# Dense graph attention over four heads, with residual addition and layer normalisation

A Trainium2 kernel in Tile, and a series of changes to it. Each change is traced through the code, then its result is given.

The fast path takes 32 row blocks, loads each block's 4096 adjacency columns into a rotating `adj_t` tile, and finds the leading entry of each row on VectorE from 64 segment maxima. GpSimd gathers the x row at the leading column, TensorE transposes it and multiplies it by the mean of the four head weights in PSUM, and ScalarE and VectorE normalise the sum with x inside `hold`, from which it is stored. A bound made of row norms and head-vector norms tests that every leading entry wins by enough for the softmax to be one-hot. Blocks with a row that fails the test are recomputed by `general`, which does the full softmax. Tile derives the waits between engines and DMAs from the tile accesses in code order, and the `bufs` counts limit how many tiles of a tag are live.

## The reference

~~~python
import numpy as np
import jax
import jax.numpy as jnp
def _softmax(x, axis=-1):
    return jax.nn.softmax(x, axis=axis)
def _gelu(x):
    return jax.nn.gelu(x, approximate=True)
def _silu(x):
    return jax.nn.silu(x)
def _sigmoid(x):
    return jax.nn.sigmoid(x)
def _layernorm(x, axis=-1, eps=1e-5):
    m = jnp.mean(x, axis=axis, keepdims=True)
    v = jnp.var(x, axis=axis, keepdims=True)
    return (x - m) / jnp.sqrt(v + eps)
def _scatter_add(tgt, idx, src, axis=0):
    return tgt.at[idx].add(src)
def _segment_sum(src, seg, n):
    return jax.ops.segment_sum(src, seg, n)
kernel_name = 'mk_adj_resnorm_d1_adj_512_30ed13'
def setup_inputs(seed: int = 0):
    np.random.seed(seed)
    _w = jnp.asarray
    def _rec_inputs():
        import jax
        import jax.numpy as jnp
        _gk = jax.random.key(seed)
        x = -0.0002928 + 1 * jax.random.normal(jax.random.fold_in(_gk, 1), (4096, 512), jnp.float32)
        _w = (1.0 + jnp.arange(4096, dtype=jnp.float32)) ** -0.5
        _w = _w / _w.mean()
        _pij = jnp.clip(0.00390625 * _w[:, None] * _w[None, :], 0.0, 1.0)
        _a = jax.random.uniform(jax.random.fold_in(_gk, 2), (4096, 4096)) < _pij
        _a = jnp.logical_or(_a, jnp.eye(4096, dtype=bool))
        _af = _a.astype(jnp.float32)
        _af = _af * jax.random.uniform(jax.random.fold_in(_gk, 3), (4096, 4096), jnp.float32, 0.05, 1e+09)
        adj = _af
        return x, adj
    x, adj = _rec_inputs()
    def _L0_gnn_setup():
        import jax, jax.numpy as jnp
        import numpy as np
        N_HEADS = 4
        N_HIDDEN = 512
        SLOPE = 0.01
        NEG = -1000000000.0
        key = jax.random.key(seed)
        k1, k2, k3, k4 = jax.random.split(key, 4)
        N, F_IN = (8192, 512)
        h = jax.random.normal(k1, (N, F_IN), dtype=jnp.float32)
        W = jax.random.normal(k2, (F_IN, N_HIDDEN * N_HEADS), dtype=jnp.float32) * 0.05
        a = jax.random.normal(k3, (N_HEADS, 2 * N_HIDDEN, 1), dtype=jnp.float32) * 0.05
        adj_mat = jnp.where(jax.random.uniform(k4, (N, N)) < 0.01, 0.0, NEG).astype(jnp.float32)
        return {'h': h, 'adj_mat': adj_mat, 'W': W, 'a': a}
    _L0_gnn_all = _L0_gnn_setup()
    _L0_gnn_in = {k: v for k, v in _L0_gnn_all.items() if k in ('W', 'a', )}
    del _L0_gnn_all
    return {
        "x": x,
        "adj": adj,
        "L0_gnn_W": _L0_gnn_in["W"],
        "L0_gnn_a": _L0_gnn_in["a"],
    }
def reference(x, adj, L0_gnn_W, L0_gnn_a):
    import jax
    import jax.numpy as jnp
    def _L0_gnn_ref(h, adj_mat, W, a):
        import jax, jax.numpy as jnp
        import numpy as np
        N_HEADS = 4
        N_HIDDEN = 512
        SLOPE = 0.01
        NEG = -1000000000.0
        N = h.shape[0]
        ht = (h @ W).reshape(N, N_HEADS, N_HIDDEN).transpose(1, 0, 2)
        a_src = a[:, :N_HIDDEN, 0]
        a_dst = a[:, N_HIDDEN:, 0]
        src = jnp.einsum('hnd,hd->hn', ht, a_src)
        dst = jnp.einsum('hnd,hd->hn', ht, a_dst)
        e = jax.nn.leaky_relu(src[:, :, None] + dst[:, None, :], SLOPE) + adj_mat[None]
        att = jax.nn.softmax(e, axis=-1)
        h_prime = jnp.einsum('hij,hjd->hid', att, ht)
        return h_prime.mean(axis=0)
    x = _layernorm(x + _L0_gnn_ref(x, adj, L0_gnn_W, L0_gnn_a), axis=-1)
    return x
~~~

## The kernel

This version passes the check below.

~~~python
from contextlib import ExitStack
import concourse.bass as bass
import concourse.tile as tile
from concourse import mybir
from concourse.bass import ds, ts
from concourse.masks import make_identity
from concourse._compat import with_exitstack
F32 = mybir.dt.float32
U32 = mybir.dt.uint32
I32 = mybir.dt.int32
AF = mybir.ActivationFunctionType
OP = mybir.AluOpType
AX = mybir.AxisListType
SLOPE = 0.01
EPS = 1e-5
LOWEST = -3.4028234663852886e38
P = 128
C = 512
E = 64
@with_exitstack
def gat_resnorm_kernel(
    ctx: ExitStack,
    tc: tile.TileContext,
    x: bass.AP,
    adj: bass.AP,
    W: bass.AP,
    a: bass.AP,
    out: bass.AP,
):
    nc = tc.nc
    N, D = x.shape
    H = a.shape[0]
    KB = D // P
    NB = N // P
    ctx.enter_context(tc.manual_schedule())
    keep = ctx.enter_context(tc.tile_pool(name="keep", bufs=1))
    ident = keep.tile([P, P], F32, name="ident")
    v = keep.tile([P, KB, 2 * H], F32, name="v")
    n_bad = keep.tile([1, NB], I32, name="n_bad")
    any_bad = keep.tile([1, 1], I32, name="any_bad")
    leading_rows(tc, x, adj, W, a, out, ident, v, n_bad, any_bad)
    flag = nc.values_load(any_bad[0:1, 0:1], min_val=0, max_val=N)
    with tc.If(flag > 0, preferred_fallthrough_block=False):
        general(tc, x, adj, W, out, ident, v, n_bad)
@with_exitstack
def leading_rows(ctx, tc, x, adj, W, a, out, ident, v, n_bad, any_bad):
    nc = tc.nc
    N, D = x.shape
    H = a.shape[0]
    KB, NB, S = D // P, N // P, N // E
    AHEAD = 5
    Q = 4
    PIECES = 4
    LATE = NB - Q
    once = ctx.enter_context(tc.tile_pool(name="once", bufs=1))
    adj_pool = ctx.enter_context(tc.tile_pool(name="adj_pool", bufs=AHEAD + 1))
    small = ctx.enter_context(tc.tile_pool(name="small", bufs=5))
    rows = ctx.enter_context(tc.tile_pool(name="rows", bufs=2))
    psum = ctx.enter_context(tc.tile_pool(name="psum", bufs=4, space=bass.MemoryType.PSUM))
    adj_rows = adj.rearrange("(p nb) m -> nb p m", nb=NB)
    adj_segs = adj.rearrange("n (s e) -> (n s) e", e=E)
    x_rows = x.rearrange("(p nb) d -> p nb d", nb=NB)
    out_rows = out.rearrange("(p nb) d -> p nb d", nb=NB)
    w_blocks = W.rearrange("(kb p) (h d) -> p kb h d", p=P, h=H)
    hold = once.tile([P, NB, D], F32, name="hold")
    w_at = NB - KB * H
    w_sum = once.tile([P, KB, D], F32, name="w_sum")
    a_rows = once.tile([2 * H, D], F32, name="a_rows")
    adj_t = {}
    def pieces(ib):
        return PIECES if ib in (0, LATE, NB - 1) else 2 if ib > LATE else 1
    def load_adj(ib):
        if 0 <= ib < NB:
            t = adj_t[ib] = adj_pool.tile([P, N], F32, name="adj_t")
            n = pieces(ib)
            for k in range(n):
                nc.sync.dma_start(t[:, ts(k, N // n)], adj_rows[ib][:, ts(k, N // n)])
    def load_x(lo, n):
        nc.sync.dma_start(hold[:, ds(lo, n), :], x_rows[:, ds(lo, n), :])
    def load_w(kb):
        nc.sync.dma_start(hold[:, ds(w_at + kb * H, H), :], w_blocks[:, kb])
    load_adj(0)
    for s in range(2):
        nc.scalar.dma_start(a_rows[ts(s, H), :], a[:, ts(s, D), :].rearrange("h d o -> h (d o)"))
    for kb in range(KB):
        load_w(kb)
        load_adj(kb + 1)
    load_x(0, Q)
    for ib in range(KB + 1, AHEAD):
        load_adj(ib)
    make_identity(nc, ident)
    first = once.tile([P, NB], U32, name="first")
    nc.gpsimd.iota(first, pattern=[[S, NB]], base=0, channel_multiplier=NB * S)
    ones = once.tile([P, P], F32, name="ones")
    nc.gpsimd.memset(ones, 1.0)
    width = once.tile([P, 1], U32, name="width")
    nc.gpsimd.iota(width, pattern=[[0, 1]], base=E, channel_multiplier=0)
    power = once.tile([P, 2], F32, name="power")
    nc.gpsimd.memset(power, -0.5)
    eps = once.tile([P, 1], F32, name="eps")
    nc.gpsimd.memset(eps, EPS)
    top = once.tile([P, NB, 8], F32, name="top")
    inner = once.tile([P, NB, 8], F32, name="inner")
    xx = once.tile([P, NB], F32, name="xx")
    nm = once.tile([P, NB], F32, name="nm")
    sd = once.tile([P, NB], F32, name="sd")
    lead_by = once.tile([P, 1], F32, name="lead_by")
    seg_of, at_of, lead_of, y_t, yt_of, o_ps = {}, {}, {}, {}, {}, {}
    def segment_maxima(ib, lo, hi):
        if lo == 0:
            seg_of[ib] = small.tile([P, S], F32, name="seg")
        n = max(pieces(ib), 2)
        for k in range(lo * n // PIECES, hi * n // PIECES):
            nc.vector.tensor_reduce(
                seg_of[ib][:, ts(k, S // n)],
                adj_t[ib][:, ts(k, N // n)].rearrange("p (s e) -> p s e", e=E), axis=AX.X, op=OP.max,
            )
    def find_segment(ib):
        seg = seg_of.pop(ib)
        nc.vector.max(out=top[:, ib, :], in_=seg)
        at = small.tile([P, 8], U32, name="at")
        nc.vector.max_index(at, top[:, ib, :], seg)
        row = small.tile([P, 1], U32, name="row")
        nc.gpsimd.tensor_tensor(row, at[:, 0:1], first[:, ib : ib + 1], op=OP.add)
        lead = small.tile([P, E], F32, name="lead", bufs=2 * Q + 1)
        nc.gpsimd.indirect_dma_start(
            out=lead, out_offset=None, in_=adj_segs,
            in_offset=bass.IndirectOffsetOnAxis(ap=row[:, :1], axis=0),
        )
        start = at_of[ib] = small.tile([P, 1], U32, name="start")
        nc.gpsimd.tensor_tensor(start, at[:, 0:1], width, op=OP.mult)
        lead_of[ib] = lead
    def gather_rows(ib, col):
        y = y_t[ib] = rows.tile([P, D], F32, name="y", bufs=4)
        nc.gpsimd.indirect_dma_start(
            out=y, out_offset=None, in_=x,
            in_offset=bass.IndirectOffsetOnAxis(ap=col[:, :1], axis=0),
        )
    def find_inner(ib):
        nc.vector.max(out=inner[:, ib, :], in_=lead_of[ib])
    def find_column(ib):
        if ib < LATE - Q:
            find_inner(ib)
        within = small.tile([P, 8], U32, name="within")
        nc.vector.max_index(within, top[:, ib, :], lead_of[ib])
        col = small.tile([P, 1], U32, name="col")
        nc.gpsimd.tensor_tensor(col, at_of.pop(ib), within[:, 0:1], op=OP.add)
        gather_rows(ib, col)
    def find_column_in_row(ib):
        col = small.tile([P, 8], U32, name="col")
        nc.vector.max_index(col, top[:, ib, :], adj_t[ib])
        gather_rows(ib, col)
    def turn(ib):
        y = y_t.pop(ib)
        tp = psum.tile([P, KB, P], F32, name="tp", bufs=2)
        for kb in range(KB):
            nc.tensor.transpose(tp[:, kb, :], y[:, ts(kb, P)], ident)
        yt = yt_of[ib] = rows.tile([P, KB, P], F32, name="yt")
        nc.scalar.copy(yt, tp)
    def residual(ib):
        o_ps[ib] = psum.tile([P, D], F32, name="o")
        nc.tensor.matmul(o_ps[ib], ident, hold[:, ib, :], start=True, stop=False)
    def products(ib, lo=0, hi=KB):
        start = ib not in o_ps
        if start:
            o_ps[ib] = psum.tile([P, D], F32, name="o")
        for kb in range(lo, hi):
            nc.tensor.matmul(
                o_ps[ib], yt_of[ib][:, kb, :], w_sum[:, kb, :],
                start=(start and kb == 0), stop=(kb == KB - 1),
            )
    def row_norm(ib):
        sq = rows.tile([P, D], F32, name="sq")
        nc.scalar.activation(sq, hold[:, ib, :], AF.Square, accum_out=xx[:, ib : ib + 1])
    def stats(ib):
        o, i = o_ps[ib], slice(ib, ib + 1)
        sq = rows.tile([P, D], F32, name="sq")
        nc.scalar.activation(sq, o, AF.Identity, scale=-1.0 / D, accum_out=nm[:, i])
        sq = rows.tile([P, D], F32, name="sq")
        nc.scalar.activation(sq, o, AF.Square, bias=nm[:, i], accum_out=sd[:, i])
    def rstd(i):
        nc.gpsimd.tensor_scalar(sd[:, i], sd[:, i], 1.0 / D, EPS, op0=OP.mult, op1=OP.add)
        nc.gpsimd.tensor_tensor(sd[:, i], sd[:, i], power[:, : i.stop - i.start], op=OP.pow)
        nc.gpsimd.tensor_mul(nm[:, i], nm[:, i], sd[:, i])
    def finish(ib):
        i = slice(ib, ib + 1)
        nc.scalar.activation(hold[:, ib, :], o_ps.pop(ib), AF.Identity, bias=nm[:, i], scale=sd[:, i])
    def finish_last(ib, residual):
        o = o_ps.pop(ib)
        if residual:
            nc.vector.tensor_add(hold[:, ib, :], o, hold[:, ib, :])
            o = hold[:, ib, :]
        st = small.tile([P, nc.vector.BN_STATS_DIM], F32, name="st", bufs=2)
        nc.vector.bn_stats(st, o)
        mv = small.tile([P, nc.vector.BN_AGGR_DIM], F32, name="mv", bufs=2)
        nc.vector.bn_aggr(mv, st)
        r = small.tile([P, 1], F32, name="r", bufs=2)
        nc.scalar.activation(r, mv[:, 1:2], AF.Sqrt, bias=eps)
        nc.vector.reciprocal(r, r)
        nc.vector.tensor_scalar(hold[:, ib, :], o, mv[:, 0:1], r, op0=OP.subtract, op1=OP.mult)
    def store(queue, lo, n):
        queue.dma_start(out_rows[:, ds(lo, n), :], hold[:, ds(lo, n), :])
    def mean_of_heads(kb):
        o = psum.tile([P, D], F32, name="o")
        for h in range(H):
            nc.tensor.matmul(o, ident, hold[:, w_at + kb * H + h, :], start=(h == 0), stop=(h == H - 1))
        nc.scalar.activation(w_sum[:, kb, :], o, AF.Copy, scale=1.0 / H)
    at_d = once.tile([P, KB, 2 * H], F32, name="at_d")
    vn = once.tile([P, 1], F32, name="vn")
    pv = psum.tile([P, KB, 2 * H], F32, name="pv", bufs=1)
    def turn_a():
        tp = psum.tile([P, KB, P], F32, name="tp", bufs=2)
        for k in range(KB):
            nc.tensor.transpose(tp[:, k, : 2 * H], a_rows[:, ts(k, P)], ident[: 2 * H, : 2 * H])
        nc.scalar.copy(at_d, tp[:, :, : 2 * H])
    def turn_w(kb, h):
        tp = psum.tile([P, KB, P], F32, name="tp", bufs=2)
        for k in range(KB):
            nc.tensor.transpose(tp[:, k, :], hold[:, w_at + kb * H + h, ts(k, P)], ident)
        wt = rows.tile([P, KB, P], F32, name="wt")
        nc.scalar.copy(wt, tp)
        return wt
    def head_vector(kb, h, wt):
        for k in range(KB):
            nc.tensor.matmul(
                pv[:, kb, h : 2 * H : H], wt[:, k, :], at_d[:, k, h : 2 * H : H],
                start=(k == 0), stop=(k == KB - 1),
            )
    def head_norms():
        nc.vector.tensor_copy(v, pv)
        vv = once.tile([P, KB, 2 * H], F32, name="vv")
        nc.vector.tensor_mul(vv, v, v)
        pn = psum.tile([P, KB, 2 * H], F32, name="px", bufs=1)
        nc.tensor.matmul(pn, ones, vv, start=True, stop=True)
        n2 = once.tile([P, 2 * H], F32, name="n2")
        nc.vector.tensor_reduce(n2, pn.rearrange("p k c -> p c k"), axis=AX.X, op=OP.add)
        nc.scalar.activation(n2, n2, AF.Sqrt)
        both = once.tile([P, H], F32, name="both")
        nc.vector.tensor_add(both, n2[:, :H], n2[:, H:])
        nc.vector.tensor_reduce(vn, both, axis=AX.X, op=OP.max)
    xg = once.tile([1, 1], F32, name="xg")
    of_bound = {}
    def bound(part):
        if part == 0:
            xm = once.tile([P, 1], F32, name="xm")
            nc.vector.tensor_reduce(xm, xx, axis=AX.X, op=OP.max)
            px = of_bound[0] = psum.tile([1, P], F32, name="px", bufs=1)
            nc.tensor.transpose(px, xm, ident)
        elif part == 1:
            nc.vector.tensor_reduce(xg, of_bound[0], axis=AX.X, op=OP.max)
            nc.scalar.activation(xg, xg, AF.Sqrt)
            pb = of_bound[1] = psum.tile([P, 1], F32, name="px", bufs=1)
            nc.tensor.matmul(pb, ones[0:1, :], xg, start=True, stop=True)
        else:
            nc.vector.tensor_mul(lead_by, of_bound[1], vn)
            nc.vector.tensor_scalar(lead_by, lead_by, 1.05, 110.0, op0=OP.mult, op1=OP.add)
    gap = once.tile([P, NB], F32, name="gap")
    def test():
        a1 = top[:, :, 0]
        nc.vector.tensor_tensor(gap, top[:, :, 1], inner[:, :, 1], op=OP.max)
        size = once.tile([P, NB], F32, name="size")
        nc.vector.scalar_tensor_tensor(size, a1, -1.0, a1, op0=OP.mult, op1=OP.max)
        nc.vector.tensor_sub(gap, a1, gap)
        nc.vector.tensor_scalar(size, size, -(2.0 ** -22), lead_by, op0=OP.mult, op1=OP.subtract)
        nc.vector.scalar_tensor_tensor(gap, gap, 0.9999, size, op0=OP.mult, op1=OP.add)
        nc.vector.tensor_scalar(gap, gap, 0.0, None, op0=OP.is_gt)
    def count():
        pg = psum.tile([1, NB], F32, name="px", bufs=1)
        nc.tensor.matmul(pg, ones[:, 0:1], gap, start=True, stop=True)
        return pg
    def report(pg):
        nc.vector.tensor_scalar(n_bad, pg, -1.0, float(P), op0=OP.mult, op1=OP.add)
        total = once.tile([1, 1], F32, name="total")
        nc.vector.tensor_reduce(total, pg, axis=AX.X, op=OP.add)
        nc.vector.tensor_scalar(any_bad, total, -1.0, float(N), op0=OP.mult, op1=OP.add)
    x_at = {lo - 1: (lo, Q) for lo in range(Q, LATE - Q, Q)}
    x_at.update({ib - 2: (ib, 1) for ib in range(LATE - Q, LATE)})
    vectors = [(kb, h) for kb in range(KB) for h in range(H)]
    vectors_at = {t: 2 if t < 3 else 1 for t in range(1, 15)}
    COLUMN, PROJECT, STATS, FINISH = 2, 3, 4, 6
    for t in range(NB):
        if t in x_at:
            load_x(*x_at[t])
        load_adj(t + AHEAD)
        middle = 1 if t == NB - 1 else 2
        segment_maxima(t, 0, middle)
        if t >= COLUMN:
            find_column(t - COLUMN)
        segment_maxima(t, middle, PIECES)
        pair = t >= FINISH and t % 2 == 0
        if pair:
            rstd(slice(t - FINISH, t - FINISH + 2))
        find_segment(t)
        if t < 2:
            mean_of_heads(t)
        elif t == 2:
            mean_of_heads(2)
            mean_of_heads(3)
        if t == 0:
            turn_a()
        turned = [(*vectors[0], turn_w(*vectors.pop(0))) for _ in range(vectors_at.get(t, 0))]
        if t == 16:
            head_norms()
        ib = t - PROJECT
        if ib >= 0:
            turn(ib)
            if ib < LATE:
                residual(ib)
        for some in turned:
            head_vector(*some)
        if ib >= 0:
            products(ib)
        if t >= STATS:
            stats(t - STATS)
            row_norm(t - STATS)
        if pair:
            finish(t - FINISH)
            finish(t - FINISH + 1)
    load_x(LATE, NB - LATE)
    for ib in range(NB - FINISH):
        store(nc.sync, ib, 1)
    find_column(NB - 2)
    rstd(slice(NB - FINISH, NB - FINISH + 2))
    find_column_in_row(NB - 1)
    for ib in range(LATE, NB):
        row_norm(ib)
    turn(NB - 3)
    bound(0)
    products(NB - 3, 0, KB - 1)
    finish(NB - FINISH)
    finish(NB - FINISH + 1)
    turn(NB - 2)
    products(NB - 3, KB - 1, KB)
    bound(1)
    bound(2)
    finish_last(NB - 4, True)
    for ib in range(LATE - Q, NB):
        find_inner(ib)
    test()
    products(NB - 2, 0, KB - 1)
    finish_last(NB - 3, True)
    turn(NB - 1)
    products(NB - 2, KB - 1, KB)
    for ib in (NB - FINISH, NB - FINISH + 1):
        store(nc.sync, ib, 1)
    residual(NB - 1)
    products(NB - 1, 0, KB - 1)
    pg = count()
    products(NB - 1, KB - 1, KB)
    for ib in (NB - 4, NB - 3):
        store(nc.sync, ib, 1)
    finish_last(NB - 2, True)
    store(nc.sync, NB - 2, 1)
    report(pg)
    finish_last(NB - 1, False)
    store(nc.scalar, NB - 1, 1)
@with_exitstack
def general(ctx, tc, x, adj, W, out, ident, v, n_bad):
    nc = tc.nc
    N, D = x.shape
    KB, NB, NCH, Q = D // P, N // P, N // C, C // P
    H = v.shape[2] // 2
    AW = 2
    const = ctx.enter_context(tc.tile_pool(name="const", bufs=1))
    x_sb = const.tile([P, NB, D], F32, name="x_sb")
    dst_b = const.tile([P, H, N], F32, name="dst_b")
    src = const.tile([P, NB, H], F32, name="src")
    w_sb = const.tile([P, KB, H * D], F32, name="w_sb")
    x_blocks = x.rearrange("(nb p) d -> p nb d", p=P)
    w_blocks = W.rearrange("(kb p) m -> p kb m", p=P)
    with ExitStack() as pre:
        sd_all = pre.enter_context(tc.tile_pool(name="all", bufs=1)).tile([2 * H, N], F32, name="sd_all")
        two = pre.enter_context(tc.tile_pool(name="two", bufs=2))
        pps = pre.enter_context(tc.tile_pool(name="pps", bufs=2, space=bass.MemoryType.PSUM))
        for g in range(NCH):
            nc.sync.dma_start(x_sb[:, ts(g, Q), :], x_blocks[:, ts(g, Q), :])
        for kb in range(KB):
            nc.sync.dma_start(w_sb[:, kb, :], w_blocks[:, kb, :])
        for g in range(NCH):
            xT = two.tile([P, KB, C], F32, name="xT")
            for q in range(Q):
                ps = pps.tile([P, KB, P], F32, name="ps_x")
                for kb in range(KB):
                    nc.tensor.transpose(ps[:, kb, :], x_sb[:, g * Q + q, ts(kb, P)], ident)
                nc.scalar.copy(xT[:, :, ts(q, P)], ps)
            ps = pps.tile([2 * H, C], F32, name="ps_sd")
            for kb in range(KB):
                nc.tensor.matmul(ps, v[:, kb, :], xT[:, kb, :], start=(kb == 0), stop=(kb == KB - 1))
            sd = sd_all[:, ts(g, C)]
            nc.vector.tensor_copy(sd, ps)
            for h in range(H):
                pb = pps.tile([P, C], F32, name="ps_b")
                one_hot = ident[: 2 * H, H + h : H + h + 1].to_broadcast([2 * H, P])
                nc.tensor.matmul(pb, one_hot, sd, start=True, stop=True)
                nc.vector.tensor_copy(dst_b[:, h, ts(g, C)], pb)
        for g in range(NCH):
            pt = pps.tile([P, Q, 2 * H], F32, name="ps_s")
            for q in range(Q):
                rows_of = sd_all[:, ds(g * Q + q, P, NB)]
                nc.tensor.transpose(pt[:, q, :], rows_of, ident[: 2 * H, : 2 * H])
            nc.vector.tensor_copy(src[:, ts(g, Q), :], pt[:, :, :H])
    adj_pool = ctx.enter_context(tc.tile_pool(name="adj_g", bufs=1))
    s_pool = ctx.enter_context(tc.tile_pool(name="s_pool", bufs=9))
    pt_pool = ctx.enter_context(tc.tile_pool(name="pt_pool", bufs=3))
    y_pool = ctx.enter_context(tc.tile_pool(name="y_pool", bufs=2))
    yt_pool = ctx.enter_context(tc.tile_pool(name="yt_pool", bufs=1))
    stat = ctx.enter_context(tc.tile_pool(name="stat", bufs=2))
    psum = ctx.enter_context(tc.tile_pool(name="psum_g", bufs=2, space=bass.MemoryType.PSUM))
    def block(ib):
        adj_t = []
        for k in range(NCH // AW):
            t = adj_pool.tile([P, AW * C], F32, name=f"adj{k}")
            nc.sync.dma_start(t, adj[ds(ib, P, NB), ts(k, AW * C)])
            adj_t.append(t)
        src_i = stat.tile([P, H], F32, name="src_i", bufs=1)
        nc.vector.tensor_copy(src_i, src[:, ds(ib, 1), :].rearrange("p o h -> p (o h)"))
        held = {}
        class Unit:
            def __init__(self, h):
                self.h = h
                self.s = []
                self.m = stat.tile([P, NCH], F32, name="m")
                self.z = stat.tile([P, NCH], F32, name="z")
                self.nm = stat.tile([P, 1], F32, name="nmx")
                self.rz = stat.tile([P, 1], F32, name="rz")
                self.pt = {}
            def add(self, c):
                s = s_pool.tile([P, C], F32, name="s")
                self.s.append(s)
                nc.scalar.activation(
                    s, dst_b[:, self.h, ts(c, C)], AF.Identity, bias=src_i[:, self.h : self.h + 1]
                )
                nc.vector.scalar_tensor_tensor(s, s, SLOPE, s, op0=OP.mult, op1=OP.max)
                k, part = divmod(c, AW)
                nc.vector.tensor_tensor_reduce(
                    out=s, in0=s, in1=adj_t[k][:, ts(part, C)], scale=1.0, scalar=LOWEST,
                    op0=OP.add, op1=OP.max, accum_out=self.m[:, c : c + 1],
                )
            def largest(self):
                nc.vector.tensor_reduce(self.nm, self.m, axis=AX.X, op=OP.max, negate=True)
            def exp(self, c):
                s = self.s[c]
                nc.scalar.activation(s, s, AF.Exp, bias=self.nm, accum_out=self.z[:, c : c + 1])
            def transpose(self, c):
                ps = psum.tile([P, Q, P], F32, name="pt_ps", bufs=3)
                for q in range(Q):
                    nc.tensor.transpose(ps[:, q, :], self.s[c][:, ts(q, P)], ident)
                pt = pt_pool.tile([P, Q, P], F32, name="pt")
                if c in (1, 3, 5):
                    nc.scalar.copy(pt, ps)
                else:
                    nc.vector.tensor_copy(pt, ps)
                self.pt[c] = pt
            def apply(self, c):
                if c == 0:
                    self.y_ps = psum.tile([P, D], F32, name="y_ps")
                pt = self.pt.pop(c)
                for q in range(Q):
                    nc.tensor.matmul(
                        self.y_ps, pt[:, q, :], x_sb[:, c * Q + q, :],
                        start=(c == 0 and q == 0), stop=(c == NCH - 1 and q == Q - 1),
                    )
            def scale(self):
                nc.vector.tensor_reduce(self.rz, self.z, axis=AX.X, op=OP.add)
                nc.vector.tensor_scalar_mul(self.rz, self.rz, float(H))
                nc.vector.reciprocal(self.rz, self.rz)
                self.y = y_pool.tile([P, D], F32, name="y_g")
                nc.vector.tensor_scalar_mul(self.y, self.y_ps, self.rz)
            def turn(self):
                ps = psum.tile([P, KB, P], F32, name="yt_ps", bufs=1)
                for kb in range(KB):
                    nc.tensor.transpose(ps[:, kb, :], self.y[:, ts(kb, P)], ident)
                self.yt = yt_pool.tile([P, KB, P], F32, name="yt_g")
                nc.scalar.copy(self.yt, ps)
            def project(self):
                h = self.h
                if h == 0:
                    held["o"] = psum.tile([P, D], F32, name="o_ps", bufs=1)
                for kb in range(KB):
                    nc.tensor.matmul(
                        held["o"], self.yt[:, kb, :], w_sb[:, kb, ts(h, D)],
                        start=(h == 0 and kb == 0), stop=(h == H - 1 and kb == KB - 1),
                    )
        def finish():
            r = y_pool.tile([P, D], F32, name="y_g")
            nc.sync.dma_start(r, x[ds(ib, P, NB), :])
            nc.vector.tensor_add(r, r, held["o"])
            st = stat.tile([P, nc.vector.BN_STATS_DIM], F32, name="st_g")
            nc.vector.bn_stats(st, r)
            mv = stat.tile([P, nc.vector.BN_AGGR_DIM], F32, name="mv_g")
            nc.vector.bn_aggr(mv, st)
            sd = stat.tile([P, 1], F32, name="sd_g")
            nc.vector.tensor_scalar_add(sd, mv[:, 1:2], EPS)
            nc.scalar.activation(sd, sd, AF.Sqrt)
            nc.vector.reciprocal(sd, sd)
            nc.vector.tensor_scalar(r, r, mv[:, 0:1], sd, op0=OP.subtract, op1=OP.mult)
            nc.sync.dma_start(out[ds(ib, P, NB), :], r)
        u = Unit(0)
        for c in range(NCH):
            u.add(c)
        u.largest()
        for c in range(NCH):
            u.exp(c)
        before = None
        for n in range(H + 1):
            after = Unit(n + 1) if n + 1 < H else None
            for c in range(NCH):
                if u is not None:
                    u.transpose(c)
                if before is not None:
                    if c == 0:
                        before.apply(NCH - 1)
                        before.scale()
                    elif c == 1:
                        before.turn()
                    elif c == 2:
                        before.project()
                if u is not None and c > 0:
                    u.apply(c - 1)
                if after is not None:
                    if c == 0:
                        after.add(0)
                    if c + 1 < NCH:
                        after.add(c + 1)
                    if c == NCH - 2:
                        after.largest()
                    if c >= NCH - 2:
                        half = NCH // 2
                        for e in range(half):
                            after.exp((c - (NCH - 2)) * half + e)
            before, u = u, after
        finish()
    with tc.For_i(0, NB, 1) as ib:
        here = nc.values_load(n_bad[0:1, ds(ib, 1)], min_val=0, max_val=P)
        with tc.If(here > 0):
            block(ib)
_INS = ['x', 'adj', 'L0_gnn_W', 'L0_gnn_a']
_OUTS = [((4096, 512), 'float32')]
def kernel(**inputs):
    import numpy as _np
    import concourse.bacc as _bacc
    import concourse.tile as _tile
    from concourse import mybir as _mybir
    from concourse.bass_utils import run_bass_kernel_spmd as _run
    nc = _bacc.Bacc("TRN2", target_bir_lowering=False, num_devices=1)
    arrays, args = {}, []
    for name in _INS:
        a = _np.ascontiguousarray(inputs[name])
        arrays[f"in_{name}_dram"] = a
        args.append(nc.dram_tensor(f"in_{name}_dram", a.shape, _mybir.dt.from_np(a.dtype), kind="ExternalInput").ap())
    for i, (shape, dtype) in enumerate(_OUTS):
        dt = _mybir.dt.from_np(_np.dtype(dtype))
        args.append(nc.dram_tensor(f"out_{i}_dram", shape, dt, kind="ExternalOutput").ap())
    with _tile.TileContext(nc) as tc:
        gat_resnorm_kernel(tc, *args)
    r = _run(nc, [arrays], core_ids=[0])
    got = tuple(r.results[0][f"out_{i}_dram"] for i in range(len(_OUTS)))
    return got[0]
~~~

## The check

Each version is built for the chip and then run in the instruction-level simulator with its race detector on. The run must end, and the outputs must be finite and agree with the reference within bounds. A version can fail by a data race (a PSUM bank conflict among them), a semaphore race, a deadlock, NaN or inf, wrong values, a read of memory that it has not written, or a refusal by the build. The simulator fills memory that was never written with NaN and refuses most reads of bytes that still belong to an earlier tile. Tile gives a tile its slot at its first write; tiles of one tag take their slots in the order in which the code first writes them, while other ready work may be reordered; a deadlock over slots is found when the kernel is built.

## Change 1, to the kernel above

~~~diff
--- before.py
+++ after.py
@@ -52,6 +52,7 @@
     Q = 4
     PIECES = 4
     LATE = NB - Q
+    BEHIND = LATE - Q
     once = ctx.enter_context(tc.tile_pool(name="once", bufs=1))
     adj_pool = ctx.enter_context(tc.tile_pool(name="adj_pool", bufs=AHEAD + 1))
     small = ctx.enter_context(tc.tile_pool(name="small", bufs=5))
@@ -139,7 +140,7 @@
     def find_inner(ib):
         nc.vector.max(out=inner[:, ib, :], in_=lead_of[ib])
     def find_column(ib):
-        if ib < LATE - Q:
+        if ib < BEHIND:
             find_inner(ib)
         within = small.tile([P, 8], U32, name="within")
         nc.vector.max_index(within, top[:, ib, :], lead_of[ib])
@@ -172,6 +173,13 @@
     def row_norm(ib):
         sq = rows.tile([P, D], F32, name="sq")
         nc.scalar.activation(sq, hold[:, ib, :], AF.Square, accum_out=xx[:, ib : ib + 1])
+    def put_by(ib):
+        if ib == BEHIND:
+            o_ps["by"] = adj_pool.tile([P, N // D, D], F32, name="adj_t")
+        nc.scalar.copy(o_ps["by"][:, ib - BEHIND, :], o_ps.pop(ib))
+    def add_x(ib):
+        nc.gpsimd.tensor_add(hold[:, ib, :], hold[:, ib, :], o_ps["by"][:, ib - BEHIND, :])
+        o_ps[ib] = hold[:, ib, :]
     def stats(ib):
         o, i = o_ps[ib], slice(ib, ib + 1)
         sq = rows.tile([P, D], F32, name="sq")
@@ -273,8 +281,7 @@
         total = once.tile([1, 1], F32, name="total")
         nc.vector.tensor_reduce(total, pg, axis=AX.X, op=OP.add)
         nc.vector.tensor_scalar(any_bad, total, -1.0, float(N), op0=OP.mult, op1=OP.add)
-    x_at = {lo - 1: (lo, Q) for lo in range(Q, LATE - Q, Q)}
-    x_at.update({ib - 2: (ib, 1) for ib in range(LATE - Q, LATE)})
+    x_at = {lo - 1: (lo, Q) for lo in range(Q, BEHIND, Q)}
     vectors = [(kb, h) for kb in range(KB) for h in range(H)]
     vectors_at = {t: 2 if t < 3 else 1 for t in range(1, 15)}
     COLUMN, PROJECT, STATS, FINISH = 2, 3, 4, 6
@@ -282,12 +289,12 @@
         if t in x_at:
             load_x(*x_at[t])
         load_adj(t + AHEAD)
-        middle = 1 if t == NB - 1 else 2
+        middle = 1 if t > LATE else 2
         segment_maxima(t, 0, middle)
         if t >= COLUMN:
             find_column(t - COLUMN)
         segment_maxima(t, middle, PIECES)
-        pair = t >= FINISH and t % 2 == 0
+        pair = FINISH <= t < BEHIND + FINISH and t % 2 == 0
         if pair:
             rstd(slice(t - FINISH, t - FINISH + 2))
         find_segment(t)
@@ -304,54 +311,67 @@
         ib = t - PROJECT
         if ib >= 0:
             turn(ib)
-            if ib < LATE:
+            if ib < BEHIND:
                 residual(ib)
         for some in turned:
             head_vector(*some)
         if ib >= 0:
             products(ib)
-        if t >= STATS:
+        if t >= BEHIND + STATS:
+            put_by(t - STATS)
+        elif t >= STATS:
             stats(t - STATS)
             row_norm(t - STATS)
         if pair:
             finish(t - FINISH)
             finish(t - FINISH + 1)
-    load_x(LATE, NB - LATE)
-    for ib in range(NB - FINISH):
+    for ib in range(BEHIND, NB):
+        load_x(ib, 1)
+    for ib in range(BEHIND):
         store(nc.sync, ib, 1)
     find_column(NB - 2)
-    rstd(slice(NB - FINISH, NB - FINISH + 2))
     find_column_in_row(NB - 1)
+    for ib in range(BEHIND, LATE - 1):
+        add_x(ib)
     for ib in range(LATE, NB):
         row_norm(ib)
     turn(NB - 3)
+    for ib in range(BEHIND, LATE):
+        row_norm(ib)
+    finish_last(NB - 4, True)
+    stats(BEHIND)
+    stats(BEHIND + 1)
+    rstd(slice(BEHIND, BEHIND + 2))
+    add_x(LATE - 1)
     bound(0)
+    for ib in range(BEHIND, NB):
+        find_inner(ib)
     products(NB - 3, 0, KB - 1)
-    finish(NB - FINISH)
-    finish(NB - FINISH + 1)
     turn(NB - 2)
     products(NB - 3, KB - 1, KB)
+    residual(NB - 1)
+    products(NB - 2, 0, 1)
     bound(1)
+    products(NB - 2, 1, KB - 1)
+    finish_last(NB - 3, True)
+    finish(BEHIND)
+    finish(BEHIND + 1)
+    turn(NB - 1)
     bound(2)
-    finish_last(NB - 4, True)
-    for ib in range(LATE - Q, NB):
-        find_inner(ib)
     test()
-    products(NB - 2, 0, KB - 1)
-    finish_last(NB - 3, True)
-    turn(NB - 1)
     products(NB - 2, KB - 1, KB)
-    for ib in (NB - FINISH, NB - FINISH + 1):
-        store(nc.sync, ib, 1)
-    residual(NB - 1)
     products(NB - 1, 0, KB - 1)
     pg = count()
     products(NB - 1, KB - 1, KB)
-    for ib in (NB - 4, NB - 3):
+    stats(BEHIND + 2)
+    stats(BEHIND + 3)
+    rstd(slice(BEHIND + 2, LATE))
+    finish_last(NB - 2, True)
+    finish(BEHIND + 2)
+    finish(BEHIND + 3)
+    report(pg)
+    for ib in (NB - 4, NB - 3, *range(BEHIND, BEHIND + 2), NB - 2, *range(BEHIND + 2, LATE)):
         store(nc.sync, ib, 1)
-    finish_last(NB - 2, True)
-    store(nc.sync, NB - 2, 1)
-    report(pg)
     finish_last(NB - 1, False)
     store(nc.scalar, NB - 1, 1)
 @with_exitstack
~~~

For blocks `BEHIND` to `LATE - 1`, the change parks the products in a tile of tag `adj_t` through `put_by`, adds x later on GpSimd through `add_x`, and reorders the tail around this. Two things are to be checked: whether the slot `o_ps["by"]` takes has had its last `adj_t` read, and whether the `xx` values written by `row_norm` give `bound` a sufficient row norm.

Tag `adj_t` has `AHEAD + 1` = 6 slots. `load_adj` makes 32 tiles, the last at t = 26, so tiles 26 to 31 hold the slots when `put_by(24)` writes the 33rd at t = 28. Tile 26 is last read by `segment_maxima` at t = 26, since `find_column` reads `lead_of` and only `find_column_in_row` rereads an adjacency tile, number 31. The copy waits for that release. `[P, 8, 512]` has the same 16 KiB per partition, and no later `adj_t` tile claims the slot before `add_x(LATE - 1)`.

In code order `row_norm` follows `add_x` for blocks 24 to 26, so their `xx` is the squared norm of x plus product. The other 29 blocks give plain x; block 27 is normed before its add. `bound` takes one maximum over all rows. A product entry has variance near 512 × 0.025² = 0.32, so altered rows average about 676 against 512, above the largest plain row, near 630. `xg` is therefore no smaller, and a larger one only sends more rows to `general`.

Verdict: it passes the check.

Result: the version passed the check.

## Change 2, on top of change 1

~~~diff
--- before.py
+++ after.py
@@ -69,7 +69,7 @@
     a_rows = once.tile([2 * H, D], F32, name="a_rows")
     adj_t = {}
     def pieces(ib):
-        return PIECES if ib in (0, LATE, NB - 1) else 2 if ib > LATE else 1
+        return PIECES if ib == 0 or ib >= LATE else 1
     def load_adj(ib):
         if 0 <= ib < NB:
             t = adj_t[ib] = adj_pool.tile([P, N], F32, name="adj_t")
~~~

The change makes `pieces` return `PIECES` for every block from `LATE` on, so blocks between `LATE` and `NB - 1` load and reduce in four parts instead of two. Two things are to be checked: whether the two `segment_maxima` calls around `middle` together write every column of `seg`, and whether each reduce reads only columns of `adj_t` whose piece has landed.

For t = 29 and 30 `pieces` gives 4, so `n = max(pieces(ib), 2)` is 4, and `middle` is 1 because t > `LATE`. The first call runs `range(0, 1)` and the second `range(1, 4)`. Each reduce writes `S // n` = 16 of the 64 columns, so k = 0 to 3 fill `seg` once each. Block 28 has `middle` 2 and splits 0, 1 and 2, 3; block 31 splits as 29 does. The tile is made only where `lo == 0`, and `find_segment(t)` stands after both calls, so it reads a complete `seg`.

`load_adj(29)` and `load_adj(30)` now issue four DMAs of 1024 columns, `ts(k, N // n)`. Reduce k reads the same `ts(k, N // n)` with the same n, so it depends on exactly one DMA. Tile makes it wait for that DMA's completion; the Trainium skill's page "DMA: Bandwidth & Descriptors" says the full 16 increments mean that all data landed. Blocks 1 to 27 have one DMA, on which both halves wait, and `find_column_in_row(NB - 1)` reads all four pieces of tile 31 and waits for each.

Verdict: it passes the check.

Result: the version passed the check.

## Change 3, on top of change 2

~~~diff
--- before.py
+++ after.py
@@ -281,7 +281,8 @@
         total = once.tile([1, 1], F32, name="total")
         nc.vector.tensor_reduce(total, pg, axis=AX.X, op=OP.add)
         nc.vector.tensor_scalar(any_bad, total, -1.0, float(N), op0=OP.mult, op1=OP.add)
-    x_at = {lo - 1: (lo, Q) for lo in range(Q, BEHIND, Q)}
+    x_at = {lo - 1: (lo, Q) for lo in range(Q, LATE - Q, Q)}
+    x_at.update({ib - 2: (ib, 1) for ib in range(LATE - Q, LATE)})
     vectors = [(kb, h) for kb in range(KB) for h in range(H)]
     vectors_at = {t: 2 if t < 3 else 1 for t in range(1, 15)}
     COLUMN, PROJECT, STATS, FINISH = 2, 3, 4, 6
@@ -343,10 +344,10 @@
     stats(BEHIND + 1)
     rstd(slice(BEHIND, BEHIND + 2))
     add_x(LATE - 1)
+    products(NB - 3, 0, KB - 1)
     bound(0)
     for ib in range(BEHIND, NB):
         find_inner(ib)
-    products(NB - 3, 0, KB - 1)
     turn(NB - 2)
     products(NB - 3, KB - 1, KB)
     residual(NB - 1)
~~~

The change adds loads of x blocks `LATE - Q` to `LATE - 1` inside the main loop through `x_at`, and issues the first `products(NB - 3, ...)` call before `bound(0)`. Two things are to be checked: whether every load into those blocks of `hold` is ordered after the W reads and before `add_x`, and whether `products(NB - 3, ...)` finds a free `o` slot at its new place.

The update adds keys 22 to 25, loading blocks 24 to 27 one at a time; keys 3, 7, 11, 15 and 19 are untouched. These blocks of `hold` first carry the W rows of kb = 2, since `w_at` is 16. Their readers are `mean_of_heads(2)` at t = 2 and `turn_w` for vectors 8 to 11, at t = 7 to 10, so each new load follows them. The loop after the main loop loads the same blocks again. Tile orders that second write after the first, both bring the same x, and nothing reads the blocks between, because `residual` and `row_norm` inside the loop stop at block 23. `add_x` stands after the second load and waits for it.

Tag `o` has 4 slots. By the loop's end `finish` has released 22 and 23 and `put_by` 24 to 27, leaving only 28, which `finish_last(NB - 4, True)` reads. `products(NB - 3, 0, KB - 1)` takes a second slot, and blocks 31 and 30 fill the other two. `turn(NB - 3)` has already written `yt_of[29]`, and `bound` uses the separate `px` bank.

Verdict: it passes the check.

Result: the version passed the check.

## Change 4, on top of change 2

~~~diff
--- before.py
+++ after.py
@@ -331,8 +331,11 @@
         store(nc.sync, ib, 1)
     find_column(NB - 2)
     find_column_in_row(NB - 1)
-    for ib in range(BEHIND, LATE - 1):
+    for ib in range(BEHIND, LATE):
         add_x(ib)
+        if ib == LATE - 2:
+            rstd(slice(BEHIND, BEHIND + 2))
+    rstd(slice(BEHIND + 2, LATE))
     for ib in range(LATE, NB):
         row_norm(ib)
     turn(NB - 3)
@@ -354,8 +357,6 @@
     bound(1)
     products(NB - 2, 1, KB - 1)
     finish_last(NB - 3, True)
-    finish(BEHIND)
-    finish(BEHIND + 1)
     turn(NB - 1)
     bound(2)
     test()
@@ -363,9 +364,10 @@
     products(NB - 1, 0, KB - 1)
     pg = count()
     products(NB - 1, KB - 1, KB)
+    finish(BEHIND)
+    finish(BEHIND + 1)
     stats(BEHIND + 2)
     stats(BEHIND + 3)
-    rstd(slice(BEHIND + 2, LATE))
     finish_last(NB - 2, True)
     finish(BEHIND + 2)
     finish(BEHIND + 3)
~~~

The change extends the early `add_x` loop to `LATE - 1`, places one `rstd` call inside it and one after it, drops the later `rstd(slice(BEHIND + 2, LATE))`, and moves two `finish` calls. Two things are to be checked: whether `sd` and `nm` hold the results of `stats` whenever `rstd` reads them, and whether `hold[:, LATE - 1, :]` receives its `o_ps["by"]` part exactly once.

`sd` is a `once` tile of `[P, NB]` with no memset; its columns are first filled by `accum_out=sd[:, i]` in `stats`. Inside the main loop `stats(t - STATS)` covers blocks 0 to 23 only, as `put_by` takes its place from t = 28. `stats(BEHIND)` and `stats(BEHIND + 1)` stand after `finish_last(NB - 4, True)`, and the calls for 26 and 27 stand later still. The new loop calls `rstd(slice(BEHIND, BEHIND + 2))` at ib = 26, ahead of all four. Its first GpSimd instruction, `tensor_scalar(sd[:, i], sd[:, i], ...)`, reads columns 24 and 25. Tile follows code order, so no earlier write exists to wait on, and the later `stats` writes wait for this read. It reads bytes that nothing has written.

For block 27 the loop now calls `add_x(27)`, and the unchanged `add_x(LATE - 1)` adds the parked product a second time. Blocks 26 and 27 also get fresh sums from `stats` with no `rstd` after them, so `finish` would scale by raw sums. Both faults only corrupt values and come later in the order, so the read of `sd` is met first.

Verdict: it reads memory that it has not written, or goes out of bounds.

Result: the version read memory that it had not written, or went out of bounds.

~~~text
RuntimeError: Attempt to read data for sbuf tensor sd_120 (id: 27) accessed memory that's uninitialized
~~~
